# A change to a kernel

A Trainium2 kernel in raw Bass. Each change is traced through the code before it is run; then its result is given, and at the end why.

## The inputs

From the reference program:

~~~python
kernel_name = 'mk_adj_resnorm_d1_adj_r2_3b2b76'
_drawn_inputs = setup_inputs
def setup_inputs(seed: int=0):
    np.random.seed(seed)
    _w = jnp.asarray
    def _rec_inputs():
        import jax
        import jax.numpy as jnp
        _gk = jax.random.key(seed)
        x = -0.0002422 + 1 * jax.random.normal(jax.random.fold_in(_gk, 1), (128, 64, 512), jnp.float32)
        _a = jax.random.bernoulli(jax.random.fold_in(_gk, 2), 0.125, (128, 64, 64))
        _a = jnp.logical_or(_a, jnp.swapaxes(_a, -1, -2))
        _a = jnp.logical_or(_a, jnp.eye(64, dtype=bool))
        adj = _a.astype(jnp.int32)
        return (x, adj)
    x, adj = _rec_inputs()
    def _L0_gnn_setup():
        import jax, jax.numpy as jnp
        import numpy as np
        IN_DIM = 512
        OUT_DIM = 512
        BATCH = 128
        NUM_OBJS = 100
        key = jax.random.key(seed)
        k1, k2, k3, k4, k5 = jax.random.split(key, 5)
        stdv = 1.0 / np.sqrt(OUT_DIM)
        feature = jax.random.normal(k1, (BATCH, NUM_OBJS, IN_DIM), dtype=jnp.float32)
        graph = jax.random.randint(k2, (BATCH, NUM_OBJS, NUM_OBJS), 0, 2, dtype=jnp.int32)
        weight = jax.random.uniform(k3, (IN_DIM, OUT_DIM), dtype=jnp.float32, minval=-stdv, maxval=stdv)
        wq = jax.random.uniform(k4, (IN_DIM, OUT_DIM), dtype=jnp.float32, minval=-stdv, maxval=stdv)
        wk = jax.random.uniform(k5, (IN_DIM, OUT_DIM), dtype=jnp.float32, minval=-stdv, maxval=stdv)
        return {'feature': feature, 'graph': graph, 'weight': weight, 'wq': wq, 'wk': wk}
    _L0_gnn_all = _L0_gnn_setup()
    _L0_gnn_in = {k: v for k, v in _L0_gnn_all.items() if k in ('weight', 'wq', 'wk')}
    del _L0_gnn_all
    return {'x': x, 'adj': adj, 'L0_gnn_weight': _L0_gnn_in['weight'], 'L0_gnn_wq': _L0_gnn_in['wq'], 'L0_gnn_wk': _L0_gnn_in['wk']}
def setup_inputs(seed=0):
    import zlib
    import numpy as np
    out = dict(_drawn_inputs(seed))
    spreads = {}
    factors = {}
    for name, (base, spread) in spreads.items():
        noise = np.random.default_rng([zlib.crc32(name.encode()), seed]).standard_normal(out[name].shape)
        drawn = base * np.exp(spread * noise) if base else spread * noise
        out[name] = jnp.asarray(drawn.astype(out[name].dtype))
    for name, factor in factors.items():
        out[name] = (out[name] * factor).astype(out[name].dtype)
    return out
~~~

## The kernel

This version passes the check below. Parts that the changes do not touch are left out, as marked.

~~~python
from contextlib import ExitStack
import concourse.bass as bass
from concourse import mybir
ALU = mybir.AluOpType
ACT = mybir.ActivationFunctionType
AX_X = mybir.AxisListType.X
F32 = mybir.dt.float32
F32R = mybir.dt.float32r
I32 = mybir.dt.int32
P = 128
Q = 32
EPS = 1e-5
HIGH, LOW = 0, 1
def gnn_layer(nc: bass.Bass, x, adj, weight, wq, wk, out):
    B, N, D = x.shape
    C = D // P
    R = 4
    TB = P // N
    GB = R * TB
    ROWS = R * P
    G = B // GB
    H = C // 2
    W = D // 2
# ... lines 24 to 31 left out
    with ExitStack() as ctx:
        def sb(name, shape, dt=F32):
            return ctx.enter_context(nc.sbuf_tensor(name, shape, dt))
        def sem(name):
            return ctx.enter_context(nc.semaphore(name))
# ... lines 37 to 42 left out
        parts = sb("parts", [P, 6, D])
# ... lines 44 to 74 left out
        product = [ctx.enter_context(nc.psum_tensor(f"product{i}", [P, D], F32)) for i in range(4)]
        raw_logits = ctx.enter_context(nc.psum_tensor("raw_logits", [P, R, 2, P], F32))
        attended = [ctx.enter_context(nc.psum_tensor(f"attended{i}", [P, D], F32)) for i in range(2)]
# ... lines 78 to 96 left out
        z_done, z_kept, z_added = sem("z_done"), sem("z_kept"), sem("z_added")
        z_high, z_low, z_low_pool = sem("z_high"), sem("z_low"), sem("z_low_pool")
        t_added, t_high, t_low = sem("t_added"), sem("t_high"), sem("t_low")
        m_kept = sem("m_kept")
        m_added, m_sums_high, m_sums_low = sem("m_added"), sem("m_sums_high"), sem("m_sums_low")
        v_ready, v_high, v_low = sem("v_ready"), sem("v_high"), sem("v_low")
        logits_ready = sem("logits_ready")
        folded = sem("folded")
        compared, mask_ready, masked = sem("compared"), sem("mask_ready"), sem("masked")
        max_ready, shifted = sem("max_ready"), sem("shifted")
        exp_ready, total_ready, inverse_ready = sem("exp_ready"), sem("total_ready"), sem("inverse_ready")
        probs_ready = sem("probs_ready")
        blocks_high, blocks_low = sem("blocks_high"), sem("blocks_low")
        out_ready = sem("out_ready")
        residual_added = sem("residual_added")
        stats_ready, moments_ready = sem("stats_ready"), sem("moments_ready")
        var_ready, rstd_ready, mean_ready = sem("var_ready"), sem("rstd_ready"), sem("mean_ready")
        shift_ready = sem("shift_ready")
        normalised, normalised_end = sem("normalised"), sem("normalised_end")
        def halves_before(g):
            return 2 * g - 2
        FIRST_TILES = (1, 2, 3, 0)
        Z_ORDER = (1, 2, 6, 5, 7, 4, 3)
        T_ORDER = (1, 2, 0, 3)
        A11, A21, A12, A22 = range(4)
        LEFT = {1: A11, 2: A12, 4: A22, 5: 4, 6: 5, 7: 6, 3: 7}
        RIGHT_SUM = {5: 0, 6: 1, 7: 2, 4: 3}
        Z_BANK = {1: 0, 6: 0, 7: 0, 4: 0, 2: 1, 5: 2, 3: 2}
        V_BANK = (1, 0, 2, 3)
        FIRST_V_BANK = (0, 1, 2, 3)
        def z_place(k, g):
            return 7 * (g - 1) + Z_ORDER.index(k) + 1
        def z_block(s, J, n):
            return zT[:, J * H:(J + 1) * H, s, n * W:(n + 1) * W]
        def two_rows(flat):
            return flat.rearrange("p (j n) -> p j n", n=W)
        FIRST_UNITS = ((1, 0), (1, 1), (2, 0), (2, 1), (3, 0), (3, 1), (1, 2), (2, 2), (3, 2), (1, 3), (2, 3), (3, 3))
        TURN_WQ_AFTER = (3, 2)
        END_BANKS = (attended[0], attended[1], product[0], product[1], attended[0])
        END = R - 1
        END_V_BANKS = (product[3], product[2])
        HALF_ROWS = (slice(0, D // 2), slice(D // 2, D))
        m_banks = [raw_logits[:, 0:2].rearrange("p r s n -> p (r s n)"),
                   raw_logits[:, 2:4].rearrange("p r s n -> p (r s n)"), attended[0][:], attended[1][:]]
        def load_tiles(queue, quadrants, first, last, loaded):
            blocks_of = slice(first * C, (last + 1) * C)
            for q in quadrants:
                queue.dma_start(x_quads[q * Q:(q + 1) * Q, blocks_of], x_cols[0, q, :, blocks_of]).then_inc(loaded, 16)
        def load_w(queue, quadrants, h):
            for q in quadrants:
                queue.dma_start(w_raw[q * Q:(q + 1) * Q, h * H:(h + 1) * H],
                                w_rows[q, :, h * H:(h + 1) * H]).then_inc(w_loaded[h], 16)
        def load_front(queue, quadrants):
            load_tiles(queue, quadrants, 1, 1, x_tile1_loaded)
            load_w(queue, quadrants, 0)
        def turned_wq(j):
            return m_banks[j].rearrange("p (b k a) -> p b k a", b=C, a=Q)
        def wq_columns(j, s):
            return wqT[:, :, s].rearrange("p b (k q a) -> p b k q a", k=C, q=C)[:, :, :, j]
        def steps(engine, step):
            step(0, 0, 0, first=True)
            step(1, 0, 1, second=True)
            with engine.Fori(0, (G - 4) // 2) as i:
                step(2 * i + 2, i + 1, 0)
                step(2 * i + 3, i + 1, 1)
            step(G - 2, (G - 2) // 2, 0)
            step(G - 1, (G - 1) // 2, 1, last=True)
        block = ctx.enter_context(nc.Block())
        @block.sync
        def _(sp):
            def load_quads(dst, src, loaded):
                for q in range(C):
                    sp.dma_start(dst[q * Q:(q + 1) * Q], src[q]).then_inc(loaded, 16)
            def load_turned(g):
                if g == 0:
                    sp.wait_ge(tile_turned, R)
                else:
                    sp.wait_ge(turned, halves_before(g) + 2)
                load_quads(x_quads[:], x_cols[g + 1], x_quads_loaded)
            def load_rows(g):
                slot = g % 2
                sp.wait_ge(stored[slot], 16 * (g // 2 + 1))
                sp.dma_start(x_sb[:, slot], x_rows[g]).then_inc(x_loaded[slot], 16)
            def store(g):
                sp.wait_ge(normalised, R * (g + 1))
                sp.dma_start(out_rows[g], x_sb[:, g % 2]).then_inc(stored[g % 2], 16)
            for slot in range(2):
# ... lines 184 to 212 left out
            for r in range(R):
                if r < END:
                    sp.wait_ge(normalised, R * (G - 1) + r + 1)
                else:
                    sp.wait_ge(normalised_end, 1)
                sp.dma_start(out_rows[G - 1, :, r], x_sb[:, 1, r]).then_inc(stored[1], 16)
# ... lines 219 to 221 left out
        def _(pe):
            def split_product(bank, stationary, moving, chunks=range(C), starts=True, last=C - 1, goes_on=False):
                for c in chunks:
                    for s, t in ((HIGH, HIGH), (HIGH, LOW), (LOW, HIGH)):
                        mm = nc.tensor.matmul(bank, stationary(c, s), moving(c, t),
                                              start=(starts and c == 0 and s == t), stop=(c == last and s == LOW),
                                              skip_group_check=goes_on)
                return mm
            def right(k, slot, kk, t):
                if k in RIGHT_SUM:
                    return t_split[:, RIGHT_SUM[k], kk, t, :]
                c = kk if k == 1 else H + kk
                n = 1 if k == 3 else 0
                return xT[:, slot, c, t, n * W:(n + 1) * W]
            def z_product(g, slot, k):
                if k in RIGHT_SUM:
                    pe.wait_ge(t_low, 4 * (g - 1) + T_ORDER.index(RIGHT_SUM[k]) + 1)
                for j in range(H):
                    mm = split_product(product[Z_BANK[k]][:, j * W:(j + 1) * W],
                                       lambda c, s: m_split[:, LEFT[k], c, s, j * P:(j + 1) * P],
                                       lambda c, s: right(k, slot, c, s), chunks=range(H), starts=k in (1, 2, 5) and j == 0,
                                       last=H - 1, goes_on=True)
                mm.then_inc(z_done, 1)
            def v_tile(slot, r, banks=V_BANK):
                split_product(product[banks[r]][:], lambda c, s: xT[:, slot, c, s, r * P:(r + 1) * P],
                              lambda c, s: w_split[:, c, s, :]).then_inc(v_ready, 1)
            def logits_of(g, slot, first=False):
                for r in range(R):
                    if first and r == 0:
                        pe.wait_ge(first_z_low, C)
                        pe.wait_ge(m_kept, H)
                    elif not first and r % H == 0:
                        pe.wait_ge(z_low, 2 * (g - 1) + r // H + 1)
                        pe.wait_ge(z_low_pool, 2 * (g - 1) + r // H + 1)
                    rows = slice(r * P, (r + 1) * P)
                    for c in range(C):
                        nc.tensor.matmul(raw_logits[:, r], zT[:, c, HIGH, rows], xT[:, slot, c, :, rows],
                                         start=(c == 0), stop=False)
                        mm = nc.tensor.matmul(raw_logits[:, r, HIGH], zT[:, c, LOW, rows],
                                              xT[:, slot, c, HIGH, rows], start=False, stop=(c == C - 1))
                mm.then_inc(logits_ready, 1)
            def v_end_half(h):
                split_product(END_V_BANKS[h][:, HALF_ROWS[h]], lambda c, s: xT[:, 1, c, s, END * P:(END + 1) * P],
                              lambda c, s: w_split[:, c, s, HALF_ROWS[h]]).then_inc(v_ready, 1)
# ... lines 266 to 288 left out
            def turn_wq(j):
                pe.wait_ge(wq_loaded[j // H], 16)
                for b in range(C):
                    mm = nc.tensor.transpose(m_banks[j][:, b * P:(b + 1) * P],
                                             wq_raw[:, j].rearrange("p (o b) -> p b o", b=C)[:, b], identity[:])
                mm.then_inc(wq_turned, 1)
            def idle_products(n):
                for _ in range(n):
                    nc.tensor.matmul(product[1][:], blocks[:, HIGH, 0, :],
                                     blocks[:, HIGH].rearrange("p r n -> p (r n)"), start=True, stop=True)
            pe.wait_ge(blocks_cleared, 1)
            idle_products(16)
            for r, c in FIRST_UNITS:
                if c == 0:
                    pe.wait_ge(tile_low, r)
                if c < H:
                    pe.wait_ge(w_low, c + 1)
                else:
                    pe.wait_ge(w_low_pool, c - H + 1)
                mm = split_product(product[FIRST_V_BANK[r]][:], lambda c, s: xT[:, 0, c, s, r * P:(r + 1) * P],
# ... lines 309 to 319 left out
                              lambda c, s: wqT[:, c, s, :]).then_inc(m_ready, 1)
            pe.wait_ge(tile_low, R)
            def first_left(c, i, s):
                block = (A11, A21, A12, A22)[2 * (c // H) + i // H]
                return m_split[:, block, c % H, s, (i % H) * P:(i % H + 1) * P]
            def first_step():
                for i in range(C):
                    if i > 0:
                        pe.wait_ge(v_low, i)
                    for c in range(C):
                        if i == 0:
                            pe.wait_ge(m_low, c + 1)
                        mm = split_product(product[i][:], lambda c, s: first_left(c, i, s),
                                           lambda c, s: xT[:, 0, c, s, :], chunks=[c])
                    mm.then_inc(first_z_ready, 1)
                pe.wait_ge(first_z_low, 1)
                v_tile(0, 0, FIRST_V_BANK)
                logits_of(0, 0, first=True)
            def step(g, half, slot, first=False, second=False, last=False):
                if first:
                    first_step()
                    return
                pe.wait_ge(turned_low, halves_before(g) + 2)
                pe.wait_ge(v_low, R if second else R * g - R + 2)
                z_product(g, slot, 1)
                z_product(g, slot, 2)
                if second:
                    pe.wait_ge(m_sums_low, H)
                pe.wait_ge(z_kept, 3 * (g - 1) + 1)
                z_product(g, slot, 6)
                pe.wait_ge(v_low, R * g - R + 3)
                z_product(g, slot, 5)
                pe.wait_ge(z_kept, 3 * (g - 1) + 2)
                z_product(g, slot, 7)
                for r in (0, 1):
                    attend(g - 1, r)
                pe.wait_ge(z_kept, 3 * (g - 1) + 3)
                z_product(g, slot, 4)
                for r in (2, 3):
                    attend(g - 1, r)
                pe.wait_ge(z_added, 3 * (g - 1) + 2)
                z_product(g, slot, 3)
                if last:
                    end_of(g, slot)
                    return
                pe.wait_ge(z_added, 3 * (g - 1) + 1)
                v_tile(slot, 0)
                logits_of(g, slot)
                v_tile(slot, 1)
                v_tile(slot, 2)
                v_tile(slot, 3)
            def end_of(g, slot):
# ... lines 372 to 385 left out
                for h in range(2):
                    attend_end(END, R + h, HALF_ROWS[h])
            steps(pe, step)
        @block.scalar
        def _(act):
            def turn_high(u, s, h, dst):
                act.wait_ge(turned, u + 1)
                nc.scalar.copy(dst[:, h * H:(h + 1) * H, HIGH, :], halfT[:, s]).then_inc(turned_high, 1)
            def tile_part(r, n):
                act.wait_ge(tile_turned, n + 1)
                nc.scalar.copy(xT[:, 0, :, HIGH, r * P:(r + 1) * P], tileT[:, r]).then_inc(tile_high, 1)
            def wq_part(j):
                act.wait_ge(wq_turned, j + 1)
                nc.scalar.copy(wq_columns(j, HIGH), turned_wq(j)).then_inc(wq_high, 1)
            def wk_part(j):
                act.wait_ge(wk_turned, j + 1)
                nc.scalar.copy(wkT[:, :, HIGH, j * P:(j + 1) * P], wk_turned_chunk[j]).then_inc(wk_high, 1)
            def w_part(c):
                act.wait_ge(w_loaded[c // H], 16 * C)
                nc.scalar.copy(w_split[:, c, HIGH, :], w_raw[:, c, :]).then_inc(w_high, 1)
            def m_part(j):
                act.wait_ge(m_ready, j + 1)
                nc.scalar.copy(m_split[:, 2 * (j // H):2 * (j // H) + 2, j % H, HIGH, :],
                               two_rows(m_banks[j])).then_inc(m_high, 1)
            def keep_m(k):
                act.wait_ge(m_ready, k + 1)
                act.wait_ge(wk_low, k + 1)
                nc.scalar.copy(parts[:, k], m_banks[k]).then_inc(m_kept, 1)
            def m_sums_part(k):
                act.wait_ge(m_added, 4 * k + 4)
                nc.scalar.copy(m_split[:, 4:8, k, HIGH, :], m_sums[k]).then_inc(m_sums_high, 1)
            def keep(g, i, k):
                act.wait_ge(z_done, z_place(k, g))
                nc.scalar.copy(parts[:, i], product[0][:]).then_inc(z_kept, 1)
            def added_part(g, i, J, n):
                act.wait_ge(z_added, 3 * (g - 1) + i + 1)
                nc.scalar.copy(z_block(HIGH, J, n), two_rows(parts[:, 3 + i])).then_inc(z_high, 1)
            def z21_part(g):
                act.wait_ge(z_done, z_place(4, g))
                nc.scalar.copy(z_block(HIGH, 1, 0), two_rows(product[0][:])).then_inc(z_high, 1)
            def first_z_part(i):
                act.wait_ge(first_z_ready, i + 1)
                nc.scalar.copy(zT[:, i, HIGH, :], product[i][:]).then_inc(first_z_high, 1)
            def t_part(g, i):
                act.wait_ge(t_added, 4 * (g - 1) + i + 1)
                nc.scalar.copy(t_split[:, i, :, HIGH, :], t_raw[:, i]).then_inc(t_high, 1)
            def v_part(g, r, n=None):
                act.wait_ge(v_ready, R * g + (r if n is None else n) + 1)
                bank = (V_BANK if n is None else FIRST_V_BANK)[r]
                nc.scalar.copy(v[:, r, HIGH, :], product[bank][:]).then_inc(v_high, 1)
            def v_end_part(h):
                act.wait_ge(v_ready, R * G + h)
                nc.scalar.copy(v[:, END, HIGH, HALF_ROWS[h]], END_V_BANKS[h][:, HALF_ROWS[h]]).then_inc(v_high, 1)
            def normalise_tile(slot, r):
                nc.scalar.activation(x_sb[:, slot, r, :], x_sb[:, slot, r, :], ACT.Identity, bias=shift[:, r:r + 1],
                                     scale=rstd[:, r:r + 1]).then_inc(normalised, 1)
            def normalise(g, slot):
                act.wait_ge(shift_ready, g + 1)
                for r in range(R):
                    normalise_tile(slot, r)
            load_front(act, (2, 3))
            tile_part(1, 0)
            w_part(0)
# ... lines 449 to 451 left out
            w_part(2)
            w_part(3)
            wq_part(0)
            wk_part(0)
            for j in range(1, C):
                wq_part(j)
            v_part(0, FIRST_TILES[0], 0)
            wk_part(1)
            v_part(0, FIRST_TILES[1], 1)
            v_part(0, FIRST_TILES[2], 2)
            wk_part(2)
            wk_part(3)
            tile_part(0, 3)
            for j in range(H):
                m_part(j)
                keep_m(j)
            for j in range(H, C):
                m_part(j)
            def step(g, half, slot, first=False, second=False, last=False):
                def turn_part(h):
                    turn_high(halves_before(g + 1) + h, h, h, xT[:, 1 - slot])
                def t_parts(tiles):
                    for i in tiles:
                        t_part(g + 1, i)
                if first:
                    m_sums_part(0)
                    first_z_part(0)
                    m_sums_part(1)
                    first_z_part(1)
                    first_z_part(2)
                    turn_part(0)
                    turn_part(1)
                    first_z_part(3)
                    v_part(g, FIRST_TILES[3], 3)
                    t_parts(T_ORDER[0:1])
                    keep(g + 1, 0, 1)
                    t_parts(T_ORDER[1:3])
                else:
                    act.wait_ge(logits_ready, g)
                    act.wait_ge(v_ready, R * g)
                    if second:
                        keep(g, 2, 7)
                        added_part(g, 0, 0, 0)
                        turn_part(0)
                    else:
                        if not last:
                            turn_part(0)
                        keep(g, 0, 1)
                        if not last:
                            turn_part(1)
                        added_part(g, 0, 0, 0)
                        keep(g, 1, 6)
                        keep(g, 2, 7)
                    added_part(g, 1, 1, 1)
                    z21_part(g)
                    if not last and not second:
                        t_parts(T_ORDER[0:2])
                    added_part(g, 2, 0, 1)
                    if not last and not second:
                        t_parts(T_ORDER[2:4])
                    if second:
                        turn_part(1)
                    act.wait_ge(out_ready, R * g)
                    v_part(g, 0)
                    normalise(g - 1, 1 - slot)
                    if not last:
                        v_part(g, 1)
                act.wait_ge(shifted, g + 1)
                nc.scalar.activation(logits[:], logits[:], ACT.Exp).then_inc(exp_ready, 1)
                if first:
                    keep(g + 1, 1, 6)
                    act.wait_ge(blocks_cleared, 1)
                act.wait_ge(probs_ready, g + 1)
                for t in range(TB):
                    nc.scalar.copy(blocks[t * N:(t + 1) * N, HIGH, :, t * N:(t + 1) * N],
                                   probs[t * N:(t + 1) * N]).then_inc(blocks_high, 1)
                if first:
                    t_parts(T_ORDER[3:4])
                if second:
                    v_part(g, 2)
                    t_parts(T_ORDER)
                    v_part(g, 3)
                if last:
                    v_part(g, 1)
                    v_part(g, 2)
                    v_end_part(0)
                    v_end_part(1)
                elif not first and not second:
                    v_part(g, 2)
                    v_part(g, 3)
            steps(act, step)
            for r in range(END):
                act.wait_ge(shift_ready, G + r)
                normalise_tile(1, r)
        @block.vector
        def _(dve):
            def turn(u, h, src, first=False):
                if not first:
                    dve.wait_ge(turned_low, u - 1)
                nc.vector.transpose(halfT[:, h].rearrange("p b (k a) -> p b k a", a=Q),
                                    src.rearrange("p k (b c) -> p b k c", c=Q)[:, h * H:(h + 1) * H]).then_inc(turned, 1)
            def turn_tile(r, loaded):
                dve.wait_ge(loaded, 16 * C)
                nc.vector.transpose(tileT[:, r].rearrange("p b (k a) -> p b k a", a=Q),
                                    x_quads[:, C * r:C * r + C].rearrange("p k (b c) -> p b k c", c=Q)
                                    ).then_inc(tile_turned, 1)
            def tile_part(r, n):
                dve.wait_ge(tile_high, n + 1)
                rows = slice(r * P, (r + 1) * P)
                nc.vector.tensor_tensor(xT[:, 0, :, LOW, rows], tileT[:, r], xT[:, 0, :, HIGH, rows].bitcast(F32),
                                        ALU.subtract).then_inc(tile_low, 1)
            def wq_part(j):
                dve.wait_ge(wq_high, j + 1)
                nc.vector.tensor_tensor(wq_columns(j, LOW), turned_wq(j), wq_columns(j, HIGH).bitcast(F32),
                                        ALU.subtract).then_inc(wq_low, 1)
            def turn_wk(j):
                dve.wait_ge(wk_loaded[j], 16 * C)
                nc.vector.transpose(wk_turned_chunk[j].rearrange("p b (k a) -> p b k a", a=Q),
                                    wk_quads[:, C * j:C * j + C].rearrange("p k (c b) -> p b k c", c=Q)
                                    ).then_inc(wk_turned, 1)
            def wk_part(j):
                dve.wait_ge(wk_high, j + 1)
                cols = slice(j * P, (j + 1) * P)
                nc.vector.tensor_tensor(wkT[:, :, LOW, cols], wk_turned_chunk[j],
                                        wkT[:, :, HIGH, cols].bitcast(F32), ALU.subtract).then_inc(wk_low, 1)
            def low_part(split, whole):
                return nc.vector.tensor_tensor(split[:, LOW, :], whole, split[:, HIGH, :].bitcast(F32), ALU.subtract)
            def m_part(j):
                dve.wait_ge(m_high, j + 1)
                if j < H:
                    dve.wait_ge(m_kept, j + 1)
                place = slice(2 * (j // H), 2 * (j // H) + 2)
                nc.vector.tensor_tensor(m_split[:, place, j % H, LOW, :], two_rows(m_banks[j]),
                                        m_split[:, place, j % H, HIGH, :].bitcast(F32), ALU.subtract).then_inc(m_low, 1)
            def add_m(k):
                near, far, sums = parts[:, k], m_banks[H + k], m_sums[k]
                dve.wait_ge(m_kept, k + 1)
                dve.wait_ge(m_ready, H + k + 1)
                dve.wait_ge(wk_low, C)
                nc.vector.tensor_tensor(sums[:, 0], near[:, W:D], far[:, W:D], ALU.add).then_inc(m_added, 1)
                nc.vector.tensor_tensor(sums[:, 2], near[:, 0:W], near[:, W:D], ALU.subtract).then_inc(m_added, 1)
                dve.wait_ge(m_added, 4 * k + 1)
                nc.vector.tensor_tensor(sums[:, 1], sums[:, 0], near[:, 0:W], ALU.subtract).then_inc(m_added, 1)
                dve.wait_ge(m_added, 4 * k + 3)
                nc.vector.tensor_tensor(sums[:, 3], far[:, 0:W], sums[:, 1], ALU.subtract).then_inc(m_added, 1)
            def m_sums_part(k):
                dve.wait_ge(m_sums_high, k + 1)
                nc.vector.tensor_tensor(m_split[:, 4:8, k, LOW, :], m_sums[k], m_split[:, 4:8, k, HIGH, :].bitcast(F32),
                                        ALU.subtract).then_inc(m_sums_low, 1)
            def add_up(g, i, k, kept):
                dve.wait_ge(z_done, z_place(k, g))
                dve.wait_ge(z_kept, 3 * (g - 1) + kept + 1)
                nc.vector.tensor_tensor(parts[:, 3 + i], product[Z_BANK[k]][:], parts[:, kept],
                                        ALU.add).then_inc(z_added, 1)
            def z21_part(g):
                dve.wait_ge(z_high, C * (g - 1) + 3)
                nc.vector.tensor_tensor(z_block(LOW, 1, 0), two_rows(product[0][:]), z_block(HIGH, 1, 0).bitcast(F32),
                                        ALU.subtract).then_inc(z_low, 1)
            def z12_part(g):
                dve.wait_ge(z_high, C * (g - 1) + 4)
                nc.vector.tensor_tensor(z_block(LOW, 0, 1), two_rows(parts[:, 5]), z_block(HIGH, 0, 1).bitcast(F32),
                                        ALU.subtract).then_inc(z_low, 1)
            def first_z_part(i):
                dve.wait_ge(first_z_high, i + 1)
                low_part(zT[:, i], product[i][:]).then_inc(first_z_low, 1)
            def w_part(c):
                dve.wait_ge(w_high, c + 1)
                low_part(w_split[:, c], w_raw[:, c, :]).then_inc(w_low, 1)
            def v_part(g, r, n=None):
                dve.wait_ge(v_high, R * g + (r if n is None else n) + 1)
                low_part(v[:, r], product[(V_BANK if n is None else FIRST_V_BANK)[r]][:]).then_inc(v_low, 1)
            def add_residual(g, slot, r):
                dve.wait_ge(out_ready, R * g + r + 1)
                nc.vector.tensor_tensor(x_sb[:, slot, r, :], attended[r % 2][:], x_sb[:, slot, r, :],
                                        ALU.add).then_inc(residual_added, 1)
            def take_stats(g, slot, r):
                dve.wait_ge(residual_added, R * g + r + 1)
                nc.vector.bn_stats(stats[:, r, :], x_sb[:, slot, r, :]).then_inc(stats_ready, 1)
            def v_end_part(h):
                dve.wait_ge(v_high, R * G + h)
                nc.vector.tensor_tensor(v[:, END, LOW, HALF_ROWS[h]], END_V_BANKS[h][:, HALF_ROWS[h]],
                                        v[:, END, HIGH, HALF_ROWS[h]].bitcast(F32), ALU.subtract).then_inc(v_low, 1)
            def add_residual_end(r, n, cols=slice(0, D)):
                dve.wait_ge(out_ready, R * (G - 1) + n)
                nc.vector.tensor_tensor(x_sb[:, 1, r, cols], END_BANKS[n - 1][:, cols], x_sb[:, 1, r, cols],
                                        ALU.add).then_inc(residual_added, 1)
            def aggregate_end(r):
                dve.wait_ge(stats_ready, R * (G - 1) + r + 1)
                aggregate([r])
            def aggregate(tiles):
                for r in tiles:
                    nc.vector.bn_aggr(moments[:, r, :], stats[:, r, :]).then_inc(moments_ready, 1)
            def make_mask(g):
                nc.vector.tensor_scalar(linked[:], adj_sb[:, bass.ts(g, R)], 0.0, None,
                                        ALU.not_equal).then_inc(compared, 1)
                dve.wait_ge(compared, g + 1)
                nc.vector.transpose(mask[:].rearrange("m r n -> m (r n)"),
                                    linked[:].rearrange("m r n -> m (r n)")).then_inc(mask_ready, 1)
            def fold_and_mask(g):
                dve.wait_ge(logits_ready, g + 1)
                for t in range(TB):
                    nc.vector.tensor_reduce(logits[t * N:(t + 1) * N],
                                            raw_logits[t * N:(t + 1) * N].rearrange("p r s n -> p r n s")
                                            [:, :, t * N:(t + 1) * N], AX_X, ALU.add).then_inc(folded, 1)
                dve.wait_ge(folded, 2 * g + 2)
                dve.wait_ge(mask_ready, g + 1)
                nc.vector.scalar_tensor_tensor(out=logits[:], in0=logits[:], scalar=0.0, in1=mask[:],
                                               op0=ALU.max, op1=ALU.mult).then_inc(masked, 1)
            def subtract_max(g):
                dve.wait_ge(masked, g + 1)
                nc.vector.tensor_reduce(neg_max[:], logits[:], AX_X, ALU.max, negate=True).then_inc(max_ready, 1)
                dve.wait_ge(max_ready, g + 1)
                nc.vector.tensor_tensor(logits[:], logits[:], neg_max[:].unsqueeze(2).broadcast_to([P, R, N]),
                                        ALU.add).then_inc(shifted, 1)
            def softmax(g, first):
                dve.wait_ge(exp_ready, g + 1)
                nc.vector.tensor_reduce(total[:], logits[:], AX_X, ALU.add).then_inc(total_ready, 1)
                dve.wait_ge(total_ready, g + 1)
                nc.vector.reciprocal(inverse[:], total[:]).then_inc(inverse_ready, 1)
                if not first:
                    dve.wait_ge(blocks_high, 2 * g)
                dve.wait_ge(inverse_ready, g + 1)
                nc.vector.tensor_tensor(probs[:], logits[:], inverse[:].unsqueeze(2).broadcast_to([P, R, N]),
                                        ALU.mult).then_inc(probs_ready, 1)
            def blocks_part(g):
                dve.wait_ge(probs_ready, g + 1)
                for t in range(TB):
                    dve.wait_ge(blocks_high, 2 * g + t + 1)
                    place = slice(t * N, (t + 1) * N)
                    nc.vector.tensor_tensor(blocks[place, LOW, :, place], probs[place],
                                            blocks[place, HIGH, :, place].bitcast(F32),
                                            ALU.subtract).then_inc(blocks_low, 1)
# ... lines 684 to 697 left out
            turn_wk(1)
            v_part(0, FIRST_TILES[0], 0)
            wk_part(1)
            turn_wk(2)
            v_part(0, FIRST_TILES[1], 1)
            wk_part(2)
            turn_wk(3)
            v_part(0, FIRST_TILES[2], 2)
            wk_part(3)
            tile_part(0, 3)
            for j in range(C):
                m_part(j)
            def turn_half(g, h, first=False):
                dve.wait_ge(x_quads_loaded, 16 * C * (g + 1))
                if first:
                    dve.wait_ge(tile_low, R)
                else:
                    dve.wait_ge(t_added, 4 * g)
                turn(halves_before(g + 1) + h, h, x_quads[:], first)
            def rest(g):
                fold_and_mask(g)
                subtract_max(g)
                v_part(g, 1)
                softmax(g, False)
                blocks_part(g)
                v_part(g, 2)
                make_mask(g + 1)
                v_part(g, 3)
            def first_step():
                for k in range(H):
                    add_m(k)
                for k in range(H):
                    m_sums_part(k)
                turn_half(0, 0, True)
                first_z_part(0)
                turn_half(0, 1, True)
                for i in range(1, C):
                    first_z_part(i)
                dve.wait_ge(adj_loaded, 16 * 8)
                make_mask(0)
                v_part(0, FIRST_TILES[3], 3)
                fold_and_mask(0)
                subtract_max(0)
                softmax(0, True)
                blocks_part(0)
            def second_step():
                add_up(1, 0, 2, 0)
                dve.wait_ge(x_loaded[0], 16)
                for r in (0, 1):
                    add_residual(0, 0, r)
                add_up(1, 1, 5, 2)
                turn_half(1, 0)
                for r in (2, 3):
                    add_residual(0, 0, r)
                z21_part(1)
                add_up(1, 2, 3, 1)
                take_stats(0, 0, 0)
                z12_part(1)
                turn_half(1, 1)
                for r in range(1, R):
                    take_stats(0, 0, r)
                dve.wait_ge(stats_ready, R)
                make_mask(1)
                aggregate(range(R))
                v_part(1, 0)
            def step(g, half, slot, last=False):
                if not last:
                    turn_half(g, 0)
                    turn_half(g, 1)
                rest(g - 1)
                add_up(g, 0, 2, 0)
                dve.wait_ge(x_loaded[1 - slot], 16 * (half + slot))
                for r in (0, 1):
                    add_residual(g - 1, 1 - slot, r)
                take_stats(g - 1, 1 - slot, 0)
                add_up(g, 1, 5, 2)
                take_stats(g - 1, 1 - slot, 1)
                for r in (2, 3):
                    add_residual(g - 1, 1 - slot, r)
                z21_part(g)
                add_up(g, 2, 3, 1)
                for r in (2, 3):
                    take_stats(g - 1, 1 - slot, r)
                dve.wait_ge(stats_ready, R * g)
                z12_part(g)
                aggregate(range(R))
                if not last:
                    v_part(g, 0)
            first_step()
            second_step()
            with dve.Fori(0, (G - 4) // 2) as i:
                step(2 * i + 2, i + 1, 0)
                step(2 * i + 3, i + 1, 1)
            step(G - 2, (G - 2) // 2, 0)
            step(G - 1, (G - 1) // 2, 1, last=True)
            fold_and_mask(G - 1)
            subtract_max(G - 1)
            softmax(G - 1, False)
            v_part(G - 1, 0)
            blocks_part(G - 1)
            v_part(G - 1, 1)
            dve.wait_ge(x_loaded[1], 16 * (G // 2))
            add_residual_end(0, 1)
            v_part(G - 1, 2)
            add_residual_end(1, 2)
            take_stats(G - 1, 1, 0)
# ... lines 804 to 824 left out
        def _(pool):
            nc.gpsimd.memset(blocks[:].bitcast(F32), 0.0).then_inc(blocks_cleared, 1)
            nc.gpsimd.memset(identity[:], 1.0).then_inc(identity_ready, 1)
            pool.wait_ge(identity_ready, 1)
            nc.gpsimd.affine_select(identity[:], identity[:], pattern=[[-1, P]], compare_op=ALU.is_equal, fill=0.0,
                                    base=0, channel_multiplier=1).then_inc(identity_ready, 1)
            for constant, value in ((eps, EPS), (minus_half, -0.5), (minus_one, -1.0)):
                nc.gpsimd.memset(constant[:], value).then_inc(constants_ready, 1)
            pool.wait_ge(constants_ready, 3)
            for c in range(H, C):
                pool.wait_ge(w_high, c + 1)
                nc.gpsimd.tensor_tensor(w_split[:, c, LOW, :], w_raw[:, c, :], w_split[:, c, HIGH, :].bitcast(F32),
                                        ALU.subtract).then_inc(w_low_pool, 1)
            def turn_low(u, h, slot):
                pool.wait_ge(turned_high, u + 1)
                nc.gpsimd.tensor_tensor(xT[:, slot, h * H:(h + 1) * H, LOW, :], halfT[:, h],
                                        xT[:, slot, h * H:(h + 1) * H, HIGH, :].bitcast(F32),
                                        ALU.subtract).then_inc(turned_low, 1)
            def scale_of(n, tiles):
                nc.gpsimd.tensor_tensor(var_eps[:, tiles], moments[:, tiles, 1], eps[:, tiles],
                                        ALU.add).then_inc(var_ready, 1)
                pool.wait_ge(var_ready, n)
                nc.gpsimd.tensor_tensor(rstd[:, tiles], var_eps[:, tiles], minus_half[:, tiles],
                                        ALU.pow).then_inc(rstd_ready, 1)
            def scale_and_shift(n, tiles):
                scale_of(n, tiles)
                pool.wait_ge(rstd_ready, n)
                nc.gpsimd.tensor_tensor(mean_rstd[:, tiles], moments[:, tiles, 0], rstd[:, tiles],
                                        ALU.mult).then_inc(mean_ready, 1)
                pool.wait_ge(mean_ready, n)
                nc.gpsimd.tensor_tensor(shift[:, tiles], mean_rstd[:, tiles], minus_one[:, tiles],
                                        ALU.mult).then_inc(shift_ready, 1)
            def added_part(g, i, high, J, n):
                pool.wait_ge(z_high, C * (g - 1) + high)
                nc.gpsimd.tensor_tensor(z_block(LOW, J, n), two_rows(parts[:, 3 + i]), z_block(HIGH, J, n).bitcast(F32),
                                        ALU.subtract).then_inc(z_low_pool, 1)
            def x_block(h, n):
                return halfT[:, h, :, n * W:(n + 1) * W]
            def add_t(g, i, first):
                in0, in1, after = ((x_block(0, 1), x_block(0, 0), 0), (x_block(1, 1), t_raw[:, 0], 1),
                                   (x_block(1, 1), x_block(0, 1), 0), (x_block(1, 0), t_raw[:, 1], 2))[i]
                if not first:
                    pool.wait_ge(t_low, 4 * (g - 2) + T_ORDER.index(i) + 1)
                elif i == 0:
                    pool.wait_ge(wk_turned, C)
                if after:
                    pool.wait_ge(t_added, 4 * (g - 1) + after)
                nc.gpsimd.tensor_tensor(t_raw[:, i], in0, in1, ALU.subtract).then_inc(t_added, 1)
            def t_part(g, i):
                pool.wait_ge(t_high, 4 * (g - 1) + T_ORDER.index(i) + 1)
                nc.gpsimd.tensor_tensor(t_split[:, i, :, LOW, :], t_raw[:, i], t_split[:, i, :, HIGH, :].bitcast(F32),
                                        ALU.subtract).then_inc(t_low, 1)
            def step(g, half, slot, first=False, second=False, last=False):
                if not last and not second:
                    for h in range(2):
                        turn_low(halves_before(g + 1) + h, h, 1 - slot)
                def scales():
                    pool.wait_ge(moments_ready, R * g)
                    pool.wait_ge(v_high, R * g - R + 2)
                    scale_and_shift(g, slice(0, R))
                if second:
                    added_part(g, 0, 1, 0, 0)
                    turn_low(halves_before(g + 1), 0, 1 - slot)
                    added_part(g, 1, 2, 1, 1)
                    turn_low(halves_before(g + 1) + 1, 1, 1 - slot)
                    scales()
                if first or second:
                    for i in (0, 1, 2):
                        add_t(g + 1, i, first)
                    if second:
                        add_t(g + 1, 3, first)
                    for i in T_ORDER[0:3]:
                        t_part(g + 1, i)
                    if first:
                        add_t(g + 1, 3, first)
                    t_part(g + 1, 3)
                    return
                added_part(g, 0, 1, 0, 0)
                if not last:
                    for i in (0, 1):
                        add_t(g + 1, i, first)
                added_part(g, 1, 2, 1, 1)
                if not last:
                    for i in (2, 3):
                        add_t(g + 1, i, first)
                    for i in T_ORDER[0:2]:
                        t_part(g + 1, i)
                scales()
                if not last:
                    for i in T_ORDER[2:4]:
                        t_part(g + 1, i)
            steps(pool, step)
            for r in range(R):
                pool.wait_ge(moments_ready, R * (G - 1) + r + 1)
                if r == 0:
                    pool.wait_ge(v_high, R * (G - 1) + 2)
                if r < END:
                    scale_and_shift(G + r, slice(r, r + 1))
                else:
                    scale_of(G + r, slice(r, r + 1))
_INS = ["x", "adj", "L0_gnn_weight", "L0_gnn_wq", "L0_gnn_wk"]
def kernel(**inputs):
    import numpy as _np
    import concourse.bacc as _bacc
    from concourse import mybir as _mybir
    from concourse.bass_utils import run_bass_kernel_spmd as _run
    nc = _bacc.Bacc("TRN2", target_bir_lowering=False, num_devices=1)
    arrays, args = {}, []
    for name in _INS:
        a = _np.ascontiguousarray(inputs[name])
        arrays[f"in_{name}"] = a
        args.append(nc.dram_tensor(f"in_{name}", a.shape, _mybir.dt.from_np(a.dtype), kind="ExternalInput").ap())
    result = nc.dram_tensor("out", inputs["x"].shape, _mybir.dt.from_np(_np.dtype("float32")),
                            kind="ExternalOutput").ap()
    gnn_layer(nc, *args, result)
    return _run(nc, [arrays], core_ids=[0]).results[0]["out"]
~~~

## The check

Each version is built for the chip and then run in the instruction-level simulator with its race detector on. The run must end, and the outputs must be finite and agree with the reference within bounds. A version can fail by a data race, a semaphore race, a deadlock, NaN or inf, wrong values, a read of memory that it has not written, or a refusal by the build. The simulator fills memory that was never written with NaN and refuses most reads of bytes that still belong to an earlier tile.

## Change 1, to the kernel above

~~~diff
--- before.py
+++ after.py
@@ -117,7 +117,7 @@
             return 2 * g - 2
         FIRST_TILES = (1, 2, 3, 0)
         Z_ORDER = (1, 2, 6, 5, 7, 4, 3)
-        T_ORDER = (1, 2, 0, 3)
+        T_ORDER = (1, 0, 2, 3)
         A11, A21, A12, A22 = range(4)
         LEFT = {1: A11, 2: A12, 4: A22, 5: 4, 6: 5, 7: 6, 3: 7}
         RIGHT_SUM = {5: 0, 6: 1, 7: 2, 4: 3}
@@ -156,9 +156,11 @@
         def steps(engine, step):
             step(0, 0, 0, first=True)
             step(1, 0, 1, second=True)
-            with engine.Fori(0, (G - 4) // 2) as i:
-                step(2 * i + 2, i + 1, 0)
-                step(2 * i + 3, i + 1, 1)
+            step(2, 1, 0, third=True)
+            step(3, 1, 1)
+            with engine.Fori(0, (G - 6) // 2) as i:
+                step(2 * i + 4, i + 2, 0)
+                step(2 * i + 5, i + 2, 1)
             step(G - 2, (G - 2) // 2, 0)
             step(G - 1, (G - 1) // 2, 1, last=True)
         block = ctx.enter_context(nc.Block())
@@ -335,7 +337,7 @@
                 pe.wait_ge(first_z_low, 1)
                 v_tile(0, 0, FIRST_V_BANK)
                 logits_of(0, 0, first=True)
-            def step(g, half, slot, first=False, second=False, last=False):
+            def step(g, half, slot, first=False, second=False, third=False, last=False):
                 if first:
                     first_step()
                     return
@@ -467,7 +469,7 @@
                 keep_m(j)
             for j in range(H, C):
                 m_part(j)
-            def step(g, half, slot, first=False, second=False, last=False):
+            def step(g, half, slot, first=False, second=False, third=False, last=False):
                 def turn_part(h):
                     turn_high(halves_before(g + 1) + h, h, h, xT[:, 1 - slot])
                 def t_parts(tiles):
@@ -483,39 +485,62 @@
                     turn_part(1)
                     first_z_part(3)
                     v_part(g, FIRST_TILES[3], 3)
-                    t_parts(T_ORDER[0:1])
+                    t_parts(T_ORDER[0:2])
                     keep(g + 1, 0, 1)
-                    t_parts(T_ORDER[1:3])
+                    t_parts(T_ORDER[2:3])
                 else:
                     act.wait_ge(logits_ready, g)
                     act.wait_ge(v_ready, R * g)
                     if second:
                         keep(g, 2, 7)
                         added_part(g, 0, 0, 0)
+                        added_part(g, 1, 1, 1)
                         turn_part(0)
+                        z21_part(g)
+                        turn_part(1)
+                        added_part(g, 2, 0, 1)
+                    elif third:
+                        keep(g, 0, 1)
+                        v_part(g - 1, 3)
+                        keep(g, 1, 6)
+                        turn_part(0)
+                        turn_part(1)
+                        keep(g, 2, 7)
+                        added_part(g, 0, 0, 0)
+                        act.wait_ge(shift_ready, g - 1)
+                        for r in (0, 1):
+                            normalise_tile(slot, r)
+                        added_part(g, 1, 1, 1)
+                        z21_part(g)
+                        for r in (2, 3):
+                            normalise_tile(slot, r)
+                        added_part(g, 2, 0, 1)
+                        t_parts(T_ORDER)
                     else:
+                        keep(g, 0, 1)
                         if not last:
                             turn_part(0)
-                        keep(g, 0, 1)
+                            turn_part(1)
+                        keep(g, 1, 6)
+                        added_part(g, 0, 0, 0)
+                        keep(g, 2, 7)
+                        added_part(g, 1, 1, 1)
+                        z21_part(g)
                         if not last:
-                            turn_part(1)
-                        added_part(g, 0, 0, 0)
-                        keep(g, 1, 6)
-                        keep(g, 2, 7)
-                    added_part(g, 1, 1, 1)
-                    z21_part(g)
-                    if not last and not second:
-                        t_parts(T_ORDER[0:2])
-                    added_part(g, 2, 0, 1)
-                    if not last and not second:
-                        t_parts(T_ORDER[2:4])
-                    if second:
-                        turn_part(1)
+                            t_parts(T_ORDER[0:2])
+                        added_part(g, 2, 0, 1)
+                        if not last:
+                            t_parts(T_ORDER[2:4])
                     act.wait_ge(out_ready, R * g)
                     v_part(g, 0)
-                    normalise(g - 1, 1 - slot)
+                    if second:
+                        t_parts(T_ORDER[0:2])
+                    else:
+                        normalise(g - 1, 1 - slot)
                     if not last:
                         v_part(g, 1)
+                    if second:
+                        t_parts(T_ORDER[2:4])
                 act.wait_ge(shifted, g + 1)
                 nc.scalar.activation(logits[:], logits[:], ACT.Exp).then_inc(exp_ready, 1)
                 if first:
@@ -529,8 +554,6 @@
                     t_parts(T_ORDER[3:4])
                 if second:
                     v_part(g, 2)
-                    t_parts(T_ORDER)
-                    v_part(g, 3)
                 if last:
                     v_part(g, 1)
                     v_part(g, 2)
@@ -714,15 +737,18 @@
                 else:
                     dve.wait_ge(t_added, 4 * g)
                 turn(halves_before(g + 1) + h, h, x_quads[:], first)
-            def rest(g):
+            def rest(g, last):
                 fold_and_mask(g)
                 subtract_max(g)
                 v_part(g, 1)
                 softmax(g, False)
                 blocks_part(g)
                 v_part(g, 2)
+                if not last:
+                    turn_half(g + 1, 0)
+                    turn_half(g + 1, 1)
+                v_part(g, 3)
                 make_mask(g + 1)
-                v_part(g, 3)
             def first_step():
                 for k in range(H):
                     add_m(k)
@@ -741,6 +767,7 @@
                 softmax(0, True)
                 blocks_part(0)
             def second_step():
+                make_mask(1)
                 add_up(1, 0, 2, 0)
                 dve.wait_ge(x_loaded[0], 16)
                 for r in (0, 1):
@@ -749,22 +776,18 @@
                 turn_half(1, 0)
                 for r in (2, 3):
                     add_residual(0, 0, r)
+                turn_half(1, 1)
                 z21_part(1)
                 add_up(1, 2, 3, 1)
                 take_stats(0, 0, 0)
                 z12_part(1)
-                turn_half(1, 1)
                 for r in range(1, R):
                     take_stats(0, 0, r)
                 dve.wait_ge(stats_ready, R)
-                make_mask(1)
                 aggregate(range(R))
                 v_part(1, 0)
-            def step(g, half, slot, last=False):
-                if not last:
-                    turn_half(g, 0)
-                    turn_half(g, 1)
-                rest(g - 1)
+            def step(g, half, slot, third=False, last=False):
+                rest(g - 1, last)
                 add_up(g, 0, 2, 0)
                 dve.wait_ge(x_loaded[1 - slot], 16 * (half + slot))
                 for r in (0, 1):
@@ -874,29 +897,32 @@
                 pool.wait_ge(t_high, 4 * (g - 1) + T_ORDER.index(i) + 1)
                 nc.gpsimd.tensor_tensor(t_split[:, i, :, LOW, :], t_raw[:, i], t_split[:, i, :, HIGH, :].bitcast(F32),
                                         ALU.subtract).then_inc(t_low, 1)
-            def step(g, half, slot, first=False, second=False, last=False):
+            def step(g, half, slot, first=False, second=False, third=False, last=False):
                 if not last and not second:
                     for h in range(2):
                         turn_low(halves_before(g + 1) + h, h, 1 - slot)
                 def scales():
                     pool.wait_ge(moments_ready, R * g)
-                    pool.wait_ge(v_high, R * g - R + 2)
+                    if not second:
+                        pool.wait_ge(normalised, R * g - R)
                     scale_and_shift(g, slice(0, R))
                 if second:
                     added_part(g, 0, 1, 0, 0)
                     turn_low(halves_before(g + 1), 0, 1 - slot)
                     added_part(g, 1, 2, 1, 1)
                     turn_low(halves_before(g + 1) + 1, 1, 1 - slot)
+                    for i in range(R):
+                        add_t(g + 1, i, first)
+                    for i in T_ORDER:
+                        t_part(g + 1, i)
                     scales()
-                if first or second:
+                    return
+                if first:
                     for i in (0, 1, 2):
                         add_t(g + 1, i, first)
-                    if second:
-                        add_t(g + 1, 3, first)
                     for i in T_ORDER[0:3]:
                         t_part(g + 1, i)
-                    if first:
-                        add_t(g + 1, 3, first)
+                    add_t(g + 1, 3, first)
                     t_part(g + 1, 3)
                     return
                 added_part(g, 0, 1, 0, 0)
~~~

### Trace

1. The hunks, in order.
   - `T_ORDER` becomes (1, 0, 2, 3). It sets `t_high`/`t_low` positions.
   - `steps` peels steps 2 (`third=True`) and 3. The loop is `(G - 6) // 2` trips from g = 4.
   - PE and ACT `step` get `third`.
   - ACT first: t tiles 1, 0, then keep, then 2.
   - ACT second: `added_part` 1 moves before `turn_part(0)`. `normalise(0)` leaves, the t parts move before Exp, and `v_part(1, 3)` leaves.
   - ACT third: `v_part(1, 3)` and `normalise_tile(0, r)` enter.
   - ACT general: `added_part(g, 0)` now precedes keep 7, and keep 0 precedes the turns.
   - DVE: `turn_half` moves inside `rest`, `make_mask` moves, and the second step's `turn_half(1, 1)` moves.
   - Pool: `scales` waits on `normalised` instead of `v_high`. In step 1 it waits on neither and comes last.

2. Trip counts. N = 64, TB = 2, GB = 8, G = 16. `steps` gives g = 0, 1, 2, 3, then five trips with g = 4..13, then 14, 15. The halves are 1, 1 for steps 2, 3 and i+2 afterwards (2 at g = 4, 6 at g = 13), equal to g // 2. DVE keeps its own loop of six trips for g = 2..13. Both cover the same steps. DVE `step` passes `last` to `rest`, and all callers match.

3. Does the new T_ORDER break a wait? ACT `t_part` waits `t_added >= 4(g-1)+i+1`, and adds still run 0, 1, 2, 3. Pool and PE use `T_ORDER.index`. For g = 1, PE k=6 waits `t_low` 1, k=5 waits 2, k=7 waits 3, k=4 waits 4. Pool produces tiles 1, 0, 2, 3 in that order. Overwriting `t_raw[0]` for g+1 waits `t_low >= 4(g-1)+2`. That covers tile 0's low part, and tile 1's high part already required `t_added` for `add_t(g, 1)`, its other reader. Overwriting `t_raw[1]` additionally waits `t_added >= 4g+1`, past `add_t(g, 3)`. Closed.

4. Is `t_split` overwritten while PE reads it? In step 1 the t parts now come earlier, but after ACT `z21_part(1)`, which waits `z_done >= 6`. Products 6, 5, 7, 4 are places 3..6, so every reader is done. Step 2 and the general step also put them after `z21_part(g)`. Closed by `act.wait_ge(z_done, z_place(4, g))`.

5. Step 1, ACT against DVE. ACT: keep 7 (`z_kept` 3), added 0 (`z_added` 1), added 1 (`z_added` 2), turn 0 (`turned` 3), z21, turn 1 (`turned` 4), added 2 (`z_added` 3). DVE: mask, add_up 0, residuals 0 and 1, add_up 1 (needs `z_kept` 3), turn 0, residuals 2 and 3, turn 1, z21 (`z_high` 3), add_up 2, z12 (`z_high` 4). DVE turn 1 needs `turned_low` 2 and `t_added` 4, both from pool step 0. ACT reaches z21 after DVE turn 0 and needs nothing from DVE turn 1 before it. There is no cycle. The `z_high` order remains added 0, added 1, z21, added 2, so the numbers used by pool and DVE still name the right blocks.

6. Step 1 on pool. Order: added 0 (`z_high` 1), turn_low 2, added 1 (`z_high` 2), turn_low 3, four adds, four t parts, scales. ACT gives t tiles 1, 0 after `out_ready` 4 and `v_part(1, 0)`, and tiles 2, 3 after `v_part(1, 1)`. That v part needs `v_ready` 6, hence logits with `z_low_pool` 2, which pool has already given. ACT no longer waits for `shift_ready` in step 1, so late scales block nothing.

7. `v_high` and `v_low` in step 2. Step 1 ends with `v_high` 7, and ACT makes 8 after keep(2, 0, 1). PE z 1 needs `v_low` 6 and z 5 needs 7, both backed by `v_high` 7. PE z 6 needs `z_kept` 4, the first keep. ACT then copies `product[3]`, which no z product uses. DVE `rest(1)` does v 1, softmax, blocks, v 2, turns for u = 4, 5, then v 3 (`v_high` 8). The next write of `product[3]` is `v_tile(0, 3)` of step 2, after logits. Those logits need z parts that follow both readers: DVE z21(2) comes after v 3. Closed.

8. The later turns. `turn_half(2, h)` waits `x_quads_loaded` 192, `t_added` 8 (pool step 1, before scales) and `turned_low` 3 and 4. ACT turns in step 2 need only these. At g = 13 the waits are `t_added` 52 and `turned_low` 25, 26, from pool step 12. At g = 15 `last` skips the turns in DVE, ACT and pool alike. `xT` of the other slot is free through `v_ready >= R*g` and `logits_ready >= g`.

9. Does removing `v_high >= R*g-R+2` expose `rstd` and `shift`? Step 1 is their first write. Step 2 waits `normalised >= 4`, the four tiles ACT handles before its t parts. Step 3 waits 8, from `normalise(1)` in ACT step 2. Step 15 waits 56, from `normalise(13)` in ACT step 14. Each is exactly the previous readers. ACT in step 2 waits `shift_ready` 1, then uses slot 0, which holds group 0. Then `normalise(1, 1)` waits `shift_ready` 2. Pool's second scales needs `moments_ready` 8 and `normalised` 4, and both precede that wait. No cycle.

10. `moments`: could DVE aggregate(1) in step 2 overwrite values pool still reads for group 0? DVE does so after `z12_part(2)`, `z_high >= 8`. ACT's eighth increment follows `act.wait_ge(shift_ready, g - 1)`, given by pool after both reads. Closed, though `normalise(0)` moved by a step.

11. ACT step 2 onward: added 0 needs `z_added` 4, DVE after `rest(1)`. Added 1 needs 5, DVE after `out_ready` 6. z21 needs `z_done` 13, added 2 needs 6. In the general step, added 0 before keep 7 waits only for DVE add_up 0, which needs z 2 and keep 0. PE z 7 waits for keep 6, already done. `parts[0..2]` are rewritten only after the previous step's `z_added` waits on ACT.

12. Masks. `make_mask(1)` at the head of step 1 overwrites `mask` after `masked` 1 was waited in `subtract_max(0)`, and `adj_loaded` was waited before. In `rest`, the mask moves behind v 3, after its reader. `compared` and `mask_ready` still rise once per group.

13. SP's order is left out. Group 0's `store` waits `normalised` 4, which now follows ACT's `turned` 5 and 6. Those need `load_turned(2)`. If SP issued `store(0)` ahead of `load_turned(2)`, both would wait for ever. `load_turned(2)` is ready at `turned` 4, in the middle of step 1, and the old `normalised` 4 came at its end, so a load-first order fits, but the lines do not show it. The bodies of attend and hidden buffer sharing are likewise unseen.

14. Weighing. All printed waits close with matching counts. The riskiest new access is group 0's normalise in step 2 against pool's rewrite of `rstd` and `shift`, closed by `pool.wait_ge(normalised, R * g - R)`. What remains is a possible hang through SP's unseen order. The forecast is a pass.

Verdict before the run: it passes the check (chance of passing: 83 in 100).

### Result

The version passed the check. It also gave the right result on a Trainium2 chip.

## Why change 1 passed

A near version failed with a data race:

~~~text
RaceCondition: Single-core race (core 0)
READ(parts) without proper synchronization with prior op WRITE(parts) which is DVE instruction #102, but this READ is only synchronized with DVE instructions through #98.
Prior Instruction I-2764 : DVE TensorTensor wait:S[z_kept]>=R[DVE_tmp_2761] out=[dt.float32@parts_set+2048:[[3072, 128], [1, 512]]] in=[dt.float32@product2_set:[[512, 128], [1, 512]], dt.float32@parts_set+1024:[[3072, 128], [1, 512]]] op=AluOpType.add  update:S[z_added]++1
[cut]
~~~

From that version to this one:

~~~diff
--- before.py
+++ after.py
@@ -511,6 +511,6 @@
                         for r in (0, 1):
                             normalise_tile(slot, r)
+                        added_part(g, 1, 1, 1)
                         z21_part(g)
-                        added_part(g, 1, 1, 1)
                         for r in (2, 3):
                             normalise_tile(slot, r)
~~~

The fragile place is the order in which ACT raises `z_high` in the new `third` branch. Pool's `added_part(g, 1, 2, 1, 1)` reads `parts[:, 4]` after only `pool.wait_ge(z_high, C * (g - 1) + high)`, which is 6 at g = 2. Here the sixth increment comes from ACT's `added_part(g, 1, 1, 1)`, which first waits `z_added >= 5`, so DVE's `add_up(2, 1, 5, 2)` has finished writing.

The near version put `z21_part(g)` ahead of it. The sixth increment then followed only `z_done >= 13`. That does not imply `z_added >= 5`, because PE waits for `z_added` 5 only after product 4, before product 3. Pool could read the sum, and the matching `zT` high block, too early.

The message fits. I-2764 adds `product2` and `parts_set+1024` (`parts[:, 2]`) into `parts_set+2048` (`parts[:, 4]`), which is `add_up(g, 1, 5, 2)`. The reader is cut from the message; after `add_up`, in the printed code only ACT's and Pool's `added_part` read `parts[:, 4]`, and ACT's read waits on `z_added`, which leaves Pool's.

The deciding rule comes from the code: a `z_high` value names a block only by its place in ACT's order. The earlier passing kernel kept added 1 before z21 in every step.

The trace in hindsight. The forecast was right. Step 5 gives the deciding rule, "added 0, added 1, z21, added 2", but for step 1 only; step 11 checks the `z_added` values 4, 5, 6 of step 2 without tying them to Pool's `z_high` 5 and 6. Step 10 uses only the eighth increment, which DVE's `z12_part(2)` awaits. The sixth increment of the new branch was therefore never tested, and step 14 ranks `rstd` and `shift` above it.

Step 1 is false in "`added_part(g, 0)` now precedes keep 7": it did before; what changed is that keep 6 now precedes it. Step 13 is false in "the old `normalised` 4 came at its end": `v_part(1, 1)`, Exp and the block copies followed it.

Step 13 rested on SP's left-out order; the pass settles that no hang arises there.

To carry over. When a branch reorders producers that share one counting semaphore, recount for each consumer on other engines which increment meets its wait, and what that producer had itself waited for, separately in every peeled step.
